# A change to a kernel

A Trainium2 kernel in Tile. Each change is traced through the code before it is run; then its result is given, and at the end why.

## The inputs

From the reference program:

~~~python
kernel_name = 'mk_adj_resnorm_d2_adj_256_610800'
def setup_inputs(seed: int = 0):
    np.random.seed(seed)
    _w = jnp.asarray
    def _rec_inputs():
        import jax
        import jax.numpy as jnp
        _gk = jax.random.key(seed)
        x = -0.0005207 + 1.001 * jax.random.normal(jax.random.fold_in(_gk, 1), (8, 2048, 256), jnp.float32)
        _a = jax.random.bernoulli(jax.random.fold_in(_gk, 2), 0.0078125, (2048, 2048))
        _a = jnp.logical_or(_a, jnp.swapaxes(_a, -1, -2))
        _a = jnp.logical_or(_a, jnp.eye(2048, dtype=bool))
        adj = _a.astype(jnp.int32)
        return x, adj
    x, adj = _rec_inputs()
    def _L0_gnn_setup():
        import jax, jax.numpy as jnp
        import numpy as np
        import math
        CHUNK = 256
        NUM_HEADS = 4
        EPS = 1e-05
        key = jax.random.key(seed)
        ks = jax.random.split(key, 12)
        B, N, F = (4, 2048, 256)
        x = jax.random.normal(ks[0], (B, N, F), dtype=jnp.float32)
        adj_matrix = jax.random.randint(ks[1], (N, N), 0, 2, dtype=jnp.int32)
        s = 1.0 / math.sqrt(F)
        Wq = jax.random.normal(ks[2], (F, F), dtype=jnp.float32) * s
        bq = jnp.zeros((F,), dtype=jnp.float32)
        Wk = jax.random.normal(ks[3], (F, F), dtype=jnp.float32) * s
        bk = jnp.zeros((F,), dtype=jnp.float32)
        Wv = jax.random.normal(ks[4], (F, F), dtype=jnp.float32) * s
        bv = jnp.zeros((F,), dtype=jnp.float32)
        Wo = jax.random.normal(ks[5], (F, F), dtype=jnp.float32) * s
        bo = jnp.zeros((F,), dtype=jnp.float32)
        gamma = jnp.ones((F,), dtype=jnp.float32)
        beta = jnp.zeros((F,), dtype=jnp.float32)
        return {'x': x, 'adj_matrix': adj_matrix, 'Wq': Wq, 'bq': bq, 'Wk': Wk, 'bk': bk, 'Wv': Wv, 'bv': bv, 'Wo': Wo, 'bo': bo, 'gamma': gamma, 'beta': beta}
    _L0_gnn_all = _L0_gnn_setup()
    _L0_gnn_in = {k: v for k, v in _L0_gnn_all.items() if k in ('Wq', 'bq', 'Wk', 'bk', 'Wv', 'bv', 'Wo', 'bo', 'gamma', 'beta', )}
    del _L0_gnn_all
    def _L1_gnn_setup():
        import jax, jax.numpy as jnp
        import numpy as np
        B, N, IN_F = (8, 1024, 256)
        N_H, D_F = (4, 64)
        NEG_SLOPE = 0.2
        key = jax.random.key(seed)
        k1, k2, k3, k4 = jax.random.split(key, 4)
        h = jax.random.normal(k1, (B, N, IN_F), dtype=jnp.float32)
        adj = jax.random.randint(k2, (N, N), 0, 2, dtype=jnp.int32)
        W = jax.random.normal(k3, (IN_F, N_H * D_F), dtype=jnp.float32) * IN_F ** (-0.5)
        a = jax.random.normal(k4, (N_H, 2 * D_F), dtype=jnp.float32) * D_F ** (-0.5)
        return {'h': h, 'adj': adj, 'W': W, 'a': a}
    _L1_gnn_all = _L1_gnn_setup()
    _L1_gnn_in = {k: v for k, v in _L1_gnn_all.items() if k in ('W', 'a', )}
    del _L1_gnn_all
    return {
        "x": x,
        "adj": adj,
        "L0_gnn_Wq": _L0_gnn_in["Wq"],
        "L0_gnn_bq": _L0_gnn_in["bq"],
        "L0_gnn_Wk": _L0_gnn_in["Wk"],
        "L0_gnn_bk": _L0_gnn_in["bk"],
        "L0_gnn_Wv": _L0_gnn_in["Wv"],
        "L0_gnn_bv": _L0_gnn_in["bv"],
        "L0_gnn_Wo": _L0_gnn_in["Wo"],
        "L0_gnn_bo": _L0_gnn_in["bo"],
        "L0_gnn_gamma": _L0_gnn_in["gamma"],
        "L0_gnn_beta": _L0_gnn_in["beta"],
        "L1_gnn_W": _L1_gnn_in["W"],
        "L1_gnn_a": _L1_gnn_in["a"],
    }
~~~

## The kernel

This version passes the check below. Parts that the changes do not touch are left out, as marked.

~~~python
from contextlib import ExitStack
import concourse.bass as bass
import concourse.tile as tile
from concourse import mybir
from concourse.masks import make_identity
from concourse._compat import with_exitstack
F32 = mybir.dt.float32
BF16 = mybir.dt.bfloat16
F8 = mybir.dt.float8e4
I32 = mybir.dt.int32
I8 = mybir.dt.int8
AF = mybir.ActivationFunctionType
ALU = mybir.AluOpType
AX = mybir.AxisListType
P = 128
CH = 512
@with_exitstack
def adj_resnorm_kernel(
    ctx: ExitStack,
    tc: tile.TileContext,
    x: bass.AP,
    adj: bass.AP,
# ... lines 23 to 36 left out
):
    nc = tc.nc
    B, N, F = x.shape
    H, D = a_src.shape
    NT = N // P
    NCH = N // CH
    KC = F // P
    HP = H // 2
    D1 = D + 1
    EPS = 1e-5
    SLOPE = 0.2
    CHUNK = 256
    NK = N // CHUNK
    KT = CHUNK // P
    QT = CH // P
    CLIP = 10.0 * 8.0
    FAR = 100.0
    BANKS = (8, 8)
    PIECES = (6, 5, 5)
    assert D == 64 and KC == HP and 2 * D == P and sum(BANKS) == NT
    ROOT_F = 16.0
    assert ROOT_F * ROOT_F == F
    SQ = 32
    QS = HP * NK
    HALVES = (slice(0, D), slice(D, P))
    WHOLE = (slice(0, P),)
    SLOTS = NCH * QS
    PAIRS = SLOTS // 2
    QP = QS // 2
    UNITS = [(m, h) for m in range(len(BANKS)) for h in range(H)]
    FIRST = [sum(BANKS[:m]) for m in range(len(BANKS))]
    TILES = len(UNITS) * NT
    STEP = TILES // SLOTS
    LATE = 10
    WIDE = max(BANKS)
    AHEAD_E = 5
    AHEAD_P = 8
    ROOMS_P = 5
    LAST = 4
    n_banks = WIDE // QT
    assert TILES == STEP * SLOTS and NT % 2 == 0 and all(n == WIDE for n in BANKS)
    consts = ctx.enter_context(tc.tile_pool(name="consts", bufs=1))
    big = ctx.enter_context(tc.tile_pool(name="big", bufs=1))
    prp = ctx.enter_context(tc.tile_pool(name="prp", bufs=6))
    ep = ctx.enter_context(tc.tile_pool(name="ep", bufs=3))
    slabs = ctx.enter_context(tc.tile_pool(name="slabs", bufs=2))
    edges = ctx.enter_context(tc.tile_pool(name="edges", bufs=6))
    blocks = ctx.enter_context(tc.tile_pool(name="blocks", bufs=2))
    small = ctx.enter_context(tc.tile_pool(name="small", bufs=2))
    psA = ctx.enter_context(tc.tile_pool(name="psA", bufs=1, space=bass.MemoryType.PSUM))
    psL = ctx.enter_context(tc.tile_pool(name="psL", bufs=1, space=bass.MemoryType.PSUM))
    ctx.enter_context(
        tc.manual_schedule(
            engines={
# ... lines 91 to 95 left out
            }
        )
    )
    turn_of, bank_of = [0], [0]
    def two_banks(shape, name):
        turn_of[0] = (turn_of[0] + 1) % 3
        return psA.tile(shape, F32, tag=f"psA{turn_of[0]}", name=name)
    def one_bank(shape, name, kind=F32):
        bank_of[0] ^= 1
        return psL.tile(shape, kind, tag=f"psL{bank_of[0]}", name=name)
    qT = big.tile([P, KC, N], F32, tag="qT", name="qT")
    kT = big.tile([P, KC, N], F32, tag="kT", name="kT")
    h1 = big.tile([P, NT, F], F32, tag="h1", name="h1")
    vaug = big.tile([P, NT, H, D1], F32, tag="vaug", name="vaug")
    clipD = [tc.dram_tile([P, NT, CH], I8, name=f"clipD{q}") for q in range(NCH)]
    edgeD = [tc.dram_tile([P, NT, n * P], F8, name=f"edgeD{m}") for m, n in enumerate(BANKS)]
    rowD = tc.dram_tile([B, H, N], F32, name="rowD")
    x1D = tc.dram_tile([B, N, F], F32, name="x1D")
    ctxD = tc.dram_tile([B, N, F], F32, name="ctxD")
    identb = consts.tile([P, P], BF16, tag="identb", name="identb")
    make_identity(nc, identb)
    identf = consts.tile([P, P], F32, tag="identf", name="identf")
    make_identity(nc, identf)
    def weights(ap, name):
        t = consts.tile([P, KC, F], F32, tag=name, name=name)
        nc.scalar.dma_start(out=t, in_=ap.rearrange("(c p) f -> p c f", p=P))
        return t
    def column(ap, name):
        t = consts.tile([P, KC], F32, tag=name, name=name)
        nc.scalar.dma_start(out=t, in_=ap.rearrange("(c p) -> p c", p=P))
        return t
    def row(ap, name):
        t = consts.tile([P, F], F32, tag=name, name=name)
        nc.scalar.dma_start(out=t, in_=ap.partition_broadcast(P))
        return t
    wk_sb = weights(wkT, "wk_sb")
    bk_sb = column(bk, "bk_sb")
# ... lines 133 to 140 left out
    w1_sb = consts.tile([P, KC, F + 2 * H], F32, tag="w1_sb", name="w1_sb")
    nc.scalar.dma_start(out=w1_sb[:, :, :F], in_=w1.rearrange("(c p) f -> p c f", p=P))
    nhalf = consts.tile([P, QT], F32, tag="nhalf", name="nhalf")
# ... lines 144 to 146 left out
    for a in (a_src, a_dst):
        a_sb = small.tile([P, F], F32, tag="acc", name="a_sb")
        nc.scalar.dma_start(out=a_sb, in_=a.rearrange("h d -> (h d)").partition_broadcast(P))
        aa.append(a_sb)
    def finish_constants():
        for k, a_sb in enumerate(aa):
            for c in range(KC):
                wa = small.tile([P, F], F32, tag="ee", name="wa")
# ... lines 155 to 175 left out
    def send():
        while outgoing:
            outgoing.pop(0)()
    pieces, slow = [], [False]
    def drip(n=1):
        while pieces and n:
            pieces.pop(0)[1]()
            n -= 1
    def post(key, transfer, dst, src):
        for k in range(QT):
            pieces.append((key, lambda k=k: transfer(out=dst(k), in_=src(k))))
        if not slow[0]:
            drip(len(pieces))
    def need(key):
        at = [k for k, piece in enumerate(pieces) if piece[0] == key]
        if at:
            drip(at[-1] + 1)
    class Masks:
        def __init__(self):
            self.pieces = [
                (QT * q + u, m) for q in range(NCH) for m in range(len(PIECES)) for u in range(QT)
            ]
            self.raw, self.bits, self.done = [], [], []
            self.next = 0
        def step(self):
            send()
            if self.next < len(self.pieces):
                t, m = self.pieces[self.next]
                n, j0 = PIECES[m], sum(PIECES[:m])
                araw = ep.tile([P, max(PIECES) * P], I32, tag="e", name="araw")
                nc.sync.dma_start(
                    out=araw[:, : n * P], in_=adj[t * P : (t + 1) * P, j0 * P : (j0 + n) * P]
                )
                self.raw.append((t, m, araw))
                self.next += 1
            if self.bits:
                t, m, ab = self.bits.pop(0)
                self.turn(t, m, ab)
            if len(self.raw) > 2 or (self.raw and self.next == len(self.pieces)):
                t, m, araw = self.raw.pop(0)
                w = PIECES[m] * P
                ab = small.tile([P, max(PIECES) * P], BF16, tag="srow", name="ab")
                nc.vector.tensor_scalar(ab[:, :w], araw[:, :w], 0, None, ALU.not_equal)
                self.bits.append((t, m, ab))
        def left(self):
            return self.next < len(self.pieces) or self.raw or self.bits
        def turn(self, t, m, ab):
# ... lines 223 to 226 left out
            clip = small.tile([P, max(PIECES), P], I8, tag="ee", name="clip")
            nc.vector.tensor_scalar(clip[:, :n], pm[:, :n], 2 * CLIP, -CLIP, ALU.mult, ALU.add)
            edge = edges.tile([P, max(PIECES), P], F8, tag="et", name="edge")
# ... lines 230 to 233 left out
            def stores():
                nc.sync.dma_start(
                    out=clipD[q][:, j0 : j0 + n, u * P : (u + 1) * P], in_=clip[:, :n]
                )
                nc.sync.dma_start(out=edgeD[mi][:, j0 : j0 + n, at : at + P], in_=edge[:, :n])
            outgoing.append(stores)
    def by_node(dram, b, g):
        return dram[b, g * CH : (g + 1) * CH, :].rearrange("(t p) f -> p t f", p=P)
    def load_x(b, g, name, t=None):
        if t is None:
            t = blocks.tile([P, QT, F], F32, tag="xb", name=name)
        at = by_node(x, b, g)
        post((name, b, g), nc.sync.dma_start, lambda k: t[:, k, :], lambda k: at[:, k, :])
        return t
    def load_squares(dst, src):
        for c in range(src.shape[1] // P):
            for a in range(P // SQ):
                f0 = c * P + a * SQ
                nc.sync.dma_start(
                    out=dst[a * SQ : (a + 1) * SQ, c, :].rearrange("r (k s) -> r k s", s=SQ),
                    in_=src[:, f0 : f0 + SQ].rearrange("(k r) s -> r k s", r=SQ),
                )
    def load_turned(dram, b, g, name, t=None):
        if t is None:
            t = blocks.tile([P, KC, CH], F32, tag="xb", name=name)
        load_squares(t, dram[b, g * CH : (g + 1) * CH, :])
        return t
    def turned_tile(name):
        if name == "xT":
            return prp.tile([P, KC, CH], F32, tag="pr", name=name)
        return blocks.tile([P, KC, CH], F32, tag="x1T", name=name, bufs=1)
    def turned(t, name):
        dst = turned_tile(name)
        nc.vector.transpose(dst.rearrange("p c n -> p (c n)"), t.rearrange("p c n -> p (c n)"))
        return dst
    idle = one_bank([P, P], "idle", BF16)
    def warm(n):
        for _ in range(n):
            nc.tensor.transpose(idle, identb, identb)
    def transposed(src, name, copy=nc.scalar.copy, first=False):
        dst = turned_tile(name)
        pt = two_banks([P, KC, CH], "pt")
# ... lines 276 to 289 left out
    def project(b, g):
        cols = slice(g * CH, (g + 1) * CH)
        st = {}
        def load():
            if b == 0:
                st["x"] = load_x(b, g, "xp")
            else:
                t = prp.tile([P, KC, CH], F32, tag="pr", name="xp") if g % 2 else None
                st["x"] = load_turned(x, b, g, "xp", t)
        def turn():
            if b:
                st["xT"] = turned(st["x"], "xT")
            else:
                st["xT"] = transposed(st["x"], "xT", nc.vector.tensor_copy, g == 0)
# ... lines 304 to 349 left out
    def load_slab(p):
        q, hp, c = where[2 * p]
        slab = slabs.tile([P, 2 * KT, CH], I8, tag="slab", name="slab")
        nc.sync.dma_start(out=slab, in_=clipD[q][:, KT * c : KT * (c + 2), :])
        slab_of[p] = slab
    def unit(s, u):
        q, hp, c = where[s]
# ... lines 357 to 370 left out
    def evict(s, u, ps):
# ... lines 372 to 377 left out
        else:
            pr = prp.tile([P, 2, CH], F32, tag="pr", name="pr")
# ... lines 380 to 389 left out
    def units_of(p):
        return [(s, u) for s in (2 * p, 2 * p + 1) for u in range(KT)]
    def burst(p):
        us = units_of(p)
        pss = [unit(*us[k]) for k in range(3)]
        evict(*us[0], pss[0])
        pss.append(unit(*us[3]))
        return list(zip(us, pss))[1:]
    def exps(s, u):
        pr = probs[s][u]
        nc.scalar.activation(pr, pr, AF.Exp, scale=0.125)
    def product(s):
        q, hp, c = where[s]
        raws[s] = small.tile([P, 2, QT, D1], F32, tag="raw", name="raw")
# ... lines 404 to 419 left out
    def normalize(s, engine=nc.gpsimd):
        q, hp, c = where[s]
        raw = raws.pop(s)
        del probs[s]
        rd = small.tile([P, 2, QT, 1], F32, tag="rd", name="rd")
        nc.vector.reciprocal(rd, raw[:, :, :, D:D1])
        if c == 0:
            accs[q, hp] = small.tile([P, QT, 2, D], F32, tag="acc", name="acc")
        accv = accs[q, hp].rearrange("p t k d -> p k t d")
        part = accv
        if c:
            part = small.tile([P, 2, QT, D], F32, tag="part", name="part", bufs=1)
        engine.tensor_mul(part, raw[:, :, :, :D], rd.to_broadcast([P, 2, QT, D]))
        if c:
            engine.tensor_add(accv, accv, part)
    sums = {}
    def send_context(b, q, hp):
        acc = accs.pop((q, hp))
        cols = slice(hp * P, (hp + 1) * P)
        nc.scalar.dma_start(
            out=by_node(ctxD, b, q)[:, :, cols], in_=acc.rearrange("p t k d -> p t (k d)")
        )
    def load_context(b, q, hp):
        t = small.tile([P, 1, CH], F32, tag="ctx", name="ctx", bufs=1)
        load_squares(t, ctxD[b, q * CH : (q + 1) * CH, hp * P : (hp + 1) * P])
        sums[q, hp] = t
    def turn_context(q, hp):
        nc.vector.transpose(qT[:, hp, q * CH : (q + 1) * CH], sums.pop((q, hp))[:, 0, :])
    def context(q, hp):
        acc = accs.pop((q, hp))
        pt = two_banks([P, CH], "pt")
        for i in range(QT):
            nc.tensor.transpose(
                pt[:, i * P : (i + 1) * P], acc[:, i].rearrange("p k d -> p (k d)"), identf
            )
        nc.scalar.copy(qT[:, hp, q * CH : (q + 1) * CH], pt)
    class Norm:
        def __init__(self, src, name):
            self.src, self.name = src, name
            self.mv = small.tile([P, QT, 2], F32, tag="mv", name="mv_" + name, bufs=3)
        def stats(self, ks, beside=False):
            sts = []
            for k in ks:
                st = small.tile([P, 6], F32, tag="st", name="st_" + self.name, bufs=4)
                nc.vector.bn_stats(st, self.src[:, k, :])
                sts.append(st)
            for k, st in zip(ks, sts):
                nc.vector.bn_aggr(self.mv[:, k, :], st)
            if ks[-1] == QT - 1:
                self.rs = small.tile([P, QT], F32, tag="rs", name="rs_" + self.name, bufs=3)
                self.off = small.tile([P, QT], F32, tag="off", name="off_" + self.name, bufs=3)
                engine = nc.gpsimd if beside else nc.vector
                engine.tensor_scalar(self.rs, self.mv[:, :, 1], EPS, None, ALU.add)
                engine.tensor_scalar(self.off, self.mv[:, :, 0], -1.0, None, ALU.mult)
                nc.gpsimd.tensor_tensor(self.rs, self.rs, nhalf, ALU.pow)
                nc.gpsimd.tensor_mul(self.off, self.off, self.rs)
        def sums(self, ks):
            for k in ks:
                junk = small.tile([P, F], BF16, tag="junk", name="junk", bufs=1)
                nc.scalar.activation(
                    junk,
                    self.src[:, k, :],
                    AF.Copy,
                    scale=-1.0 / (F * ROOT_F),
                    accum_out=self.mv[:, k, 0:1],
                )
        def squares(self, ks):
            for k in ks:
                junk = small.tile([P, F], BF16, tag="junk", name="junk", bufs=1)
                nc.scalar.activation(
                    junk,
                    self.src[:, k, :],
                    AF.Square,
                    scale=1.0 / ROOT_F,
                    bias=self.mv[:, k, 0:1],
                    accum_out=self.mv[:, k, 1:2],
                )
        def factors(self, engine=nc.vector):
            self.rs = small.tile([P, QT], F32, tag="rs", name="rs_" + self.name, bufs=3)
            self.off = small.tile([P, QT], F32, tag="off", name="off_" + self.name, bufs=3)
            engine.tensor_scalar(self.rs, self.mv[:, :, 1], EPS, None, ALU.add)
            engine.tensor_scalar(self.off, self.mv[:, :, 0], ROOT_F, None, ALU.mult)
            nc.gpsimd.tensor_tensor(self.rs, self.rs, nhalf, ALU.pow)
            nc.gpsimd.tensor_mul(self.off, self.off, self.rs)
        def apply(self, dst):
            for k in range(QT):
                nc.scalar.activation(
                    dst[:, k, :],
                    self.src[:, k, :],
                    AF.Identity,
                    bias=self.off[:, k : k + 1],
                    scale=self.rs[:, k : k + 1],
                )
    class Between:
        def __init__(self, b, g, sd, waug, room=None):
            self.b, self.g, self.sd, self.waug = b, g, sd, waug
            self.r = load_x(b, g, "xg", room)
            self.y = blocks.tile([P, QT, F], F32, tag="y", name="y")
        def bias(self):
            need(("xg", self.b, self.g))
            row = bo_sb.unsqueeze(1).to_broadcast([P, QT, F])
            nc.vector.tensor_add(self.r, self.r, row)
        def shift(self):
            row = beta_sb.unsqueeze(1).to_broadcast([P, QT, F])
            nc.vector.tensor_add(self.r, self.r, row)
        def output(self, us, parts=HALVES):
# ... lines 526 to 541 left out
            self.po = po
        def add(self, us):
            here = slice(us[0], us[0] + len(us))
            nc.vector.tensor_add(self.y[:, here, :], self.po, self.r[:, here, :])
            if us[0] == 0:
                self.a = Norm(self.y, "a")
        def scale(self):
            row = gamma_sb.unsqueeze(1).to_broadcast([P, QT, F])
            nc.vector.tensor_mul(self.y, self.y, row)
        def again(self):
            nc.vector.tensor_add(self.y, self.y, self.r)
            self.b2 = Norm(self.y, "b")
        def finish(self):
            self.b2.apply(self.y)
            nc.scalar.dma_start(out=by_node(x1D, self.b, self.g), in_=self.y)
        def load(self, t=None):
            self.t = load_turned(x1D, self.b, self.g, "x1t", t)
        def turn(self):
            self.x1T = turned(self.t, "x1T")
        def turn_all(self):
            self.x1T = transposed(self.y, "x1T")
        def values(self, us, parts=HALVES):
# ... lines 564 to 582 left out
    every = tuple(range(QT))
    FIRST_OF = {
# ... lines 585 to 588 left out
    MIDDLE_OF = {
# ... lines 590 to 594 left out
    FINALLY_OF = {
        4: lambda o: o.a.sums(every),
        5: lambda o: o.a.squares(every),
        6: lambda o: o.a.apply(o.y),
    }
    LAST_OF = {
# ... lines 601 to 603 left out
    NEXT_MIDDLE = {
        0: lambda o: o.again(),
        3: lambda o: o.b2.factors(),
        4: lambda o: o.load(),
        5: lambda o: o.turn(),
    }
    NEXT_FINALLY = {
        0: lambda o: o.b2.sums(every),
        1: lambda o: o.b2.squares(every),
        3: lambda o: o.finish(),
    }
    NEXT_LAST = {
# ... lines 616 to 618 left out
    def factors(b, sd, waug):
        s, d = sd[:, :H, :], sd[:, H:, :]
        top = small.tile([P, H], F32, tag="top", name="top")
        topb = top.unsqueeze(2).to_broadcast([P, H, NT])
        ed = small.tile([P, H, NT], F32, tag="ed", name="ed", bufs=1)
        gd = small.tile([P, H, NT], F32, tag="gd", name="gd")
        st = {}
        banks = one_bank if b + 1 < B else two_banks
        def most():
            nc.vector.tensor_reduce(top, d, AX.X, ALU.max)
            pt = banks([P, CH], "pt")
            nc.tensor.transpose(pt[:H, :P], top, identf)
            st["most"] = small.tile([H, 1], F32, tag="most", name="most")
            nc.vector.tensor_reduce(st["most"], pt[:H, :P], AX.X, ALU.max)
        def spread():
            pb = banks([P, CH], "pb")
            nc.tensor.matmul(
                pb[:, :H],
                lhsT=st["most"].to_broadcast([H, P]),
                rhs=identf[:H, :H],
                start=True,
                stop=True,
            )
            nc.vector.tensor_copy(top, pb[:, :H])
            nc.vector.tensor_add(s, s, topb)
            nc.vector.tensor_scalar(s, s, FAR, None, ALU.min)
            nc.scalar.activation(s, s, AF.Exp, scale=1.0 - SLOPE)
            nc.vector.tensor_sub(d, d, topb)
            nc.vector.tensor_scalar(d, d, -FAR, None, ALU.max)
            nc.scalar.activation(ed, d, AF.Exp)
            nc.scalar.activation(gd, d, AF.Exp, scale=SLOPE - 1.0)
        def rows():
            pr = banks([P, CH], "pr1")
            nc.tensor.transpose(pr[: H * NT, :P], s.rearrange("p h t -> p (h t)"), identf)
            flat = small.tile([H * NT, P], F32, tag="flat", name="flat", bufs=1)
            st["flat"] = flat
            nc.scalar.copy(flat, pr[: H * NT, :P])
            nc.scalar.dma_start(out=rowD[b].rearrange("h (t p) -> (h t) p", p=P), in_=flat)
            nc.gpsimd.tensor_copy(waug[:, :, :, D], ed.rearrange("p h t -> p t h"))
            for h in range(H if b + 1 < B else 1):
                weigh(h)
        def weigh(h):
            nc.gpsimd.tensor_mul(
                waug[:, :, h, :D],
                waug[:, :, h, :D],
                ed[:, h, :].unsqueeze(2).to_broadcast([P, NT, D]),
            )
        def first_row(dst):
            for t in range(WIDE):
                nc.tensor.matmul(
                    dst[:, t * P : (t + 1) * P],
                    lhsT=identf[: H * NT, t : t + 1].to_broadcast([H * NT, P]),
                    rhs=st["flat"],
                    start=True,
                    stop=True,
                )
        return gd, [most, spread, rows, weigh, first_row]
    class Layer1:
        def __init__(self, b, gd, waug):
            self.b, self.gd, self.waug = b, gd, waug
            self.made = self.used = 0
            self.rows, self.edge, self.e = {}, {}, {}
            self.tail, self.held = [], []
            self.room, self.extra = (ep, "e"), []
            self.alone = b == B - 1
            self.masks = {}
            self.begun, self.lifted = 0, {}
        def begin(self):
            if self.alone:
                self.load_masks(1)
            else:
                for k in range(AHEAD_E):
                    self.load_edge(k)
        def load_masks(self, m):
            pool, tag = ((big, "vaug"), (blocks, "waug"))[m]
            self.masks[m] = pool.tile([P, NT, WIDE * P], F8, tag=tag, name="et")
            if m == 0:
                for k in range(QT):
                    self.load_part(m, k)
        def load_part(self, m, k):
            js = slice(k * NT // QT, (k + 1) * NT // QT)
            nc.sync.dma_start(out=self.masks[m][:, js, :], in_=edgeD[m][:, js, :])
        def start(self, first_row=None):
            if not self.alone:
                self.load_row(0)
            else:
                self.lifted[0] = psA.tile([P, WIDE * P], F32, tag="psA0", name="rowp")
                first_row(self.lifted[0])
                self.rows[0] = psA.tile([P, WIDE * P], F32, tag="psA1", name="rowa")
                first_row(self.rows[0])
                self.ngd = small.tile([P, H, NT], F32, tag="ngd", name="ngd", bufs=1)
                nc.vector.tensor_scalar(self.ngd, self.gd, -1.0, None, ALU.mult)
        def load_row(self, n):
            if n < len(UNITS):
                m, h = UNITS[n]
                srow = small.tile([P, WIDE * P], F32, tag="srow", name="srow")
                i0, w = FIRST[m] * P, BANKS[m] * P
                row, c = rowD[self.b, h, i0 : i0 + w], w // QT
                post(
# ... lines 718 to 720 left out
                    lambda k: row[k * c : (k + 1) * c].partition_broadcast(P),
                )
                self.rows[n] = srow
        def lift(self, n):
            if n < len(UNITS):
                self.lifted[n] = psA.tile([P, WIDE * P], F32, tag=f"psA{n % 2}", name="rowp")
                nc.scalar.copy(self.lifted[n], self.rows[n])
        def load_edge(self, k):
            n, j = k // NT, k % NT
            if n < len(UNITS):
                m, _ = UNITS[n]
                et = edges.tile([P, WIDE * P], F8, tag="et", name="et")
                nc.sync.dma_start(out=et, in_=edgeD[m][:, j, :])
                self.edge[k] = et
        def mask(self, k):
            if self.alone:
                return self.masks[UNITS[k // NT][0]][:, k % NT, :]
            return self.edge.pop(k)
        def by_pool(self, k):
            return self.alone and k % 3 == 2 and k > 2
        def make_ahead(self, k):
            while self.begun < min(k + AHEAD_P + 1, TILES):
# ... lines 743 to 746 left out
                n, j = t // NT, t % NT
                _, h = UNITS[n]
                if t // 3 % ROOMS_P < 3:
                    e = ep.tile([P, WIDE * P], F32, tag="e", name="e")
                else:
                    e = blocks.tile([P, WIDE * P], F32, tag="y", name="e")
# ... lines 753 to 757 left out
        def make(self):
            if self.made == TILES:
                return
            k = self.made
            n, j = k // NT, k % NT
            _, h = UNITS[n]
            if j == (1 if self.alone else NT // 2):
                self.load_row(n + 1)
            self.made += 1
            if not self.alone:
                drip()
                if j == 0:
                    need(("row", self.b, n))
                self.load_edge(k + AHEAD_E)
                pool, tag = self.room
                if self.extra:
                    e = self.extra.pop(0)
                else:
                    e = pool.tile([P, WIDE * P], F32, tag=tag, name="e")
                row = self.rows[n]
            else:
                if j == NT // 2:
                    self.lift(n + 1)
                self.make_ahead(k)
                if self.by_pool(k):
                    return
                e = prp.tile([P, WIDE * P], F32, tag="pr", name="e")
                row = self.lifted[n]
            def like(t):
                return t if len(e.shape) == 2 else t.rearrange("p (c n) -> p c n", c=e.shape[1])
            nc.vector.scalar_tensor_tensor(
                e,
                like(row),
                self.gd[:, h, j : j + 1],
                like(self.mask(k)),
                op0=ALU.max,
                op1=ALU.mult,
            )
            self.e[k] = e
        def use(self):
            k = self.used
            n, j = k // NT, k % NT
            m, h = UNITS[n]
            if j == 0:
                if self.alone and n % 2:
                    pa = psA.tile([P, n_banks, CH], F32, tag="psA2", name="pa")
                    self.pa = [
                        pa[:, i, : QT * D1].rearrange("p (q d) -> p q d", d=D1)
                        for i in range(n_banks)
                    ]
                else:
                    self.pa = [
                        psL.tile([P, QT, D1], F32, tag=f"psL{i}", name="pa")
                        for i in range(n_banks)
                    ]
            e = self.e.pop(k)
            def block(e, i, z):
                if len(e.shape) == 2:
                    return e[:, i * P + z * D : i * P + (z + 1) * D]
                at = i % QT * P + z * D
                return e[:, i // QT, at : at + D]
            def products(e, j, tiles):
                for i in tiles:
                    for z in range(2):
                        nc.tensor.matmul(
                            self.pa[i // QT][z * D : (z + 1) * D, i % QT, :],
                            lhsT=block(e, i, z),
                            rhs=self.waug[:, j, h, :],
                            start=(j == 0 and i % QT == 0),
                            stop=(j == NT - 1 and i % QT == QT - 1),
                            skip_group_check=True,
                        )
            if self.alone and k >= TILES - LAST:
                products(e, j, range(QT))
                self.held.append((e, j))
                if k == TILES - 1:
                    for each in self.held:
                        products(*each, range(QT, BANKS[m]))
            else:
                products(e, j, range(BANKS[m]))
            self.used += 1
            if j == NT - 1 and not (self.b == B - 1 and n == len(UNITS) - 1):
                raw = small.tile([P, WIDE, D1], F32, tag="sums", name="sums", bufs=1)
                for i, pa in enumerate(self.pa):
                    nc.scalar.copy(raw[:, i * QT : (i + 1) * QT, :], pa)
                self.tail.append(self.close(n, raw, self.pa))
        def rest(self, steps):
            for _ in range(steps):
                if self.tail and next(self.tail[0], None) is None:
                    self.tail.pop(0)
        def close(self, u, raw, pas):
            m, h = UNITS[u]
            n = BANKS[m]
            wide = self.alone and u < len(UNITS) - 2
            if wide:
                yield 1
            dn = small.tile([P, n, 1], F32, tag="dn", name="dn")
            if self.alone:
                for i, pa in enumerate(pas):
                    k = slice(i * QT, (i + 1) * QT)
                    nc.vector.tensor_scalar(dn[:, k, :], pa[:, :, D:D1], 1e-30, None, ALU.max)
            else:
                nc.vector.tensor_scalar(dn, raw[:, :, D:D1], 1e-30, None, ALU.max)
            nc.vector.reciprocal(dn, dn)
            yield 1
            by_pool = self.alone or (self.b == B - 2 and u > len(UNITS) - 3)
            if by_pool:
                v = raw[:, :, :D]
                nc.gpsimd.tensor_mul(v, v, dn.to_broadcast([P, n, D]))
            for k in range(n):
                if k == n // 2:
                    yield 1
                if not by_pool:
                    v = raw[:, k, :D]
                    nc.scalar.activation(v, v, AF.Copy, scale=dn[:, k, :])
            yield 1
            ee = small.tile([P, n, D], F32, tag="ee", name="ee")
            hp = raw[:, :, :D]
            nc.scalar.activation(ee, hp, AF.Exp)
            nc.scalar.activation(hp, hp, AF.Relu)
            yield 1
            if wide:
                yield 1
            nc.vector.scalar_tensor_tensor(
                h1[:, FIRST[m] : FIRST[m] + n, h * D : (h + 1) * D],
                ee,
                1.0,
                hp,
                op0=ALU.min,
                op1=ALU.add,
            )
        def step(self):
            self.rest(1 + (len(self.tail) > 1))
            for _ in range(STEP):
                self.make()
                self.use()
    class Close:
        def __init__(self, b, g, home):
            self.b, self.g = b, g
            self.h = h1[:, QT * g : QT * (g + 1), :]
            if len(home) == 3:
                pool, tag, bufs = home
                self.x = pool.tile([P, QT, F], F32, tag=tag, name="x1g", bufs=bufs)
# ... lines 901 to 910 left out
            )
        def add(self, engine=nc.vector):
            need(("x1g", self.b, self.g))
            engine.tensor_add(self.h, self.h, self.x)
            self.n = Norm(self.h, "c")
        def finish(self):
            o = self.x
            self.n.apply(o)
            to = by_node(out, self.b, self.g)
            outgoing.append(
                lambda: post(
                    ("out", self.b, self.g),
                    nc.sync.dma_start,
                    lambda k: to[:, k, :],
                    lambda k: o[:, k, :],
                )
            )
        def add_most(self):
            f = slice(0, (H - 1) * D)
            nc.gpsimd.tensor_add(self.h[:, :, f], self.h[:, :, f], self.x[:, :, f])
        def last(self, pa):
            f = slice((H - 1) * D, F)
            dn = small.tile([P, QT, 1], F32, tag="dn", name="dn")
            nc.vector.tensor_scalar(dn, pa[:, :, D:D1], 1e-30, None, ALU.max)
            nc.vector.reciprocal(dn, dn)
            hh = small.tile([P, QT, D], F32, tag="raw", name="hh")
            nc.vector.tensor_mul(hh, pa[:, :, :D], dn.to_broadcast([P, QT, D]))
            ee = small.tile([P, QT, D], F32, tag="ee", name="ee")
            nc.scalar.activation(ee, hh, AF.Exp)
            hp = small.tile([P, QT, D], F32, tag="acc", name="hp")
            nc.vector.scalar_tensor_tensor(
                hp, hh, 0.0, self.x[:, :, f], op0=ALU.max, op1=ALU.add
            )
            yield 1
            nc.vector.scalar_tensor_tensor(
                self.h[:, :, f], ee, 1.0, hp, op0=ALU.min, op1=ALU.add
            )
            self.n = Norm(self.h, "c")
            self.n.stats(tuple(range(QT)))
            yield 1
            o = self.x
            to = by_node(out, self.b, self.g)
            for k in range(QT):
                rs, off = self.n.rs[:, k : k + 1], self.n.off[:, k : k + 1]
                src, dst = self.h[:, k, :], o[:, k, :]
                if k % 2:
                    nc.vector.tensor_scalar(dst, src, rs, off, ALU.mult, ALU.add)
                    nc.sync.dma_start(out=to[:, k - 1 : k + 1, :], in_=o[:, k - 1 : k + 1, :])
                else:
                    nc.scalar.activation(dst, src, AF.Identity, bias=off, scale=rs)
    HOME = (blocks, "xb", 2)
    HOME_Y = (blocks, "y", 2)
    class Closing:
        def __init__(self, b, table):
            self.b, self.table, self.of = b, table, {}
        def do(self, s, *kinds):
            for g, step, *more in self.table.get(s, ()):
                if step not in kinds:
                    continue
                if step == "load":
                    self.of[g] = Close(self.b, g, more if len(more) > 1 else more[0])
                elif step == "finish":
                    self.of[g].finish()
                elif step == "add":
                    self.of[g].add()
                elif step == "pool":
                    self.of[g].add(nc.gpsimd)
                elif step == "stats":
                    self.of[g].n.stats((0, 1, 2, 3), True)
                elif step == "most":
                    self.of[g].add_most()
                elif step == "sums":
                    self.of[g].n.sums((0, 1, 2, 3))
                elif step == "squares":
                    self.of[g].n.squares((0, 1, 2, 3))
                elif step == "factors":
                    self.of[g].n.factors()
# ... lines 988 to 991 left out
    for _ in range(2):
# ... lines 993 to 996 left out
        _, _, keys, values, queries = groups[g]
# ... lines 998 to 1018 left out
    CLOSING = {
# ... lines 1020 to 1033 left out
    CLOSING_EARLY = {
# ... lines 1035 to 1041 left out
    CLOSING_ALONE = {
# ... lines 1043 to 1050 left out
    ENDING = {
# ... lines 1052 to 1063 left out
    lower = None
    for b in range(B):
        waug = blocks.tile([P, NT, H, D1], F32, tag="waug", name="waug")
        sd = small.tile([P, 2 * H, NT], F32, tag="sd", name="sd", bufs=1)
# ... lines 1068 to 1073 left out
        group = before = None
        for p in range(PAIRS):
# ... lines 1076 to 1093 left out
            if not slow[0]:
                drip(len(pieces))
            def hook(now, later):
                if group and i in now:
                    now[i](group)
                if before and i in later:
                    later[i](before)
# ... lines 1101 to 1108 left out
            if ending:
                room = kT[:, 0, : QT * F].rearrange("p (t f) -> p t f", f=F)
                last = Between(b, NCH - 1, sd, waug, room)
            hook(FIRST_OF, {})
            if i == QP - 1 and q > 1:
                turn_context(q, 0)
# ... lines 1115 to 1127 left out
            else:
                if more:
                    evict(*waiting[1][0], waiting[1][1])
                    exps(*us[2])
                if not lower and masks.left():
                    masks.step()
            if ending:
                last.bias()
                lower.room = prp, "pr"
            hook(MIDDLE_OF, NEXT_MIDDLE)
            for each in closings:
                each.do(p, "add", "factors")
            if i == 2 and q:
                turn_context(q - 1, 1)
# ... lines 1142 to 1156 left out
            elif more:
                evict(*waiting[2][0], waiting[2][1])
                exps(*us[3])
                if lone:
                    lower.rest(1)
                    for _ in range(1 + (p == PAIRS - 3)):
                        lower.make()
            if i == 0 and q:
                send_context(b, q - 1, 1)
# ... lines 1166 to 1174 left out
                along.make()
                along.use()
            elif ending:
                lower.use()
                normalize(s0, nc.vector)
            else:
                normalize(s0)
                if not lower and masks.left() and (p < QP - 2 or p % 2 == 0):
                    masks.step()
            if p == PAIRS - 1 and not ending:
                turns[0].pop(0)()
                group.again()
            product(s1)
            if along and more:
                exps(*us[3])
            hook(LAST_OF, NEXT_LAST)
            hook(FINALLY_OF, NEXT_FINALLY)
            for each in closings:
                each.do(p, "sums", "squares", "finish")
        normalize(SLOTS - 1, nc.gpsimd if b + 1 < B else nc.vector)
        slow[0] = False
        send()
        before = group
        gd, fs = factors(b, sd, waug)
        group = None
        def begin():
            nonlocal group
            group = Between(b, NCH - 1, sd, waug) if b + 1 < B else last
        def ctx():
            context(NCH - 1, 1)
        coming = Layer1(b, gd, waug)
        spare.clear()
        parts = WHOLE if b + 1 < B else HALVES
        def start_next():
            for us, ps in burst(0):
                evict(*us, ps)
        def group_shift():
            group.shift()
        early = [
# ... lines 1214 to 1216 left out
            lambda: before.load(ep.tile([P, KC, CH], F32, tag="e", name="x1t") if b + 1 < B else None),
            lambda: before.turn(),
            lambda: before.values((0, 1), parts),
            lambda: before.values((2, 3), parts),
        ]
        steps = [
            lambda: group.bias(),
            lambda: group.output(every, parts),
            lambda: group.add(every),
            lambda: (group.shift(), group.a.stats(every)),
            lambda: group.a.apply(group.y),
            lambda: (group.scale(), group.again(), group.b2.stats(every)),
            lambda: group.finish(),
            lambda: group.turn_all(),
            lambda: group.values((0, 1), parts),
            lambda: group.values((2, 3), parts),
        ]
        if b + 1 < B:
            (k0, v0, q0), (l1, t1, k1, v1, q1), (l2, t2, k2, v2, q2), (l3, t3, k3, v3, q3) = turns
            rest = [lambda: lower.rest(1)] if lower else []
            order = [begin, early[0], *rest, l1, k0, ctx, early[2], v0, steps[0], *rest, steps[1], t1, l2, *rest]
            order += [q0, steps[2], early[3], steps[3], l3, k1, *rest, steps[4], v1, early[4], t2, q1]
            order += [steps[5], k2, steps[6], early[5], early[6], steps[7], coming.begin, v2, t3]
            order += [lambda: [load_slab(p) for p in range(2)], steps[8], steps[9]]
            order += [lambda: k3(fs[0]), fs[1], lambda: q2(fs[2]), coming.start, v3, start_next]
            order += [lambda: [exps(*us) for us in units_of(0)], q3, coming.make, coming.make]
        else:
            M, U, R = lower.make, lower.use, lambda: lower.rest(1)
            b2 = lambda: before.b2
            order = [begin, U, U, U, ctx, before.again, M, U, lambda: b2().sums(every), steps[1], M]
            order += [lambda: b2().squares(every), lambda: b2().factors(nc.gpsimd), steps[2]]
            order += [lambda: group.a.stats(every), U, U, U, early[2], M, U, M, U, steps[4], before.turn_all]
            order += [lambda: coming.load_masks(0), group_shift, M, U, early[5], early[6], steps[5]]
            order += [M, U, R, M, U, R, steps[6], M, U, M, steps[7], U, R, M, M, steps[8], R, M, U, R, M, M]
            order += [steps[9], U, U, fs[0], U, fs[1], fs[2], U, lambda: coming.start(fs[4])]
            assert sum(p is U for p in order) + 1 == LATE * STEP
            assert sum(p is M for p in order) + 2 + 5 >= LATE * STEP
        for piece in order:
            send()
            piece()
        send()
        undone = lower.tail if lower else []
        lower = coming
        if b + 1 == B:
            lower.begin()
        lower.tail += undone
    closing, ending = Closing(B - 2, CLOSING_ALONE), Closing(B - 1, ENDING)
    weigh = fs[3]
    lower.rest(4)
    for _ in range(STEP):
        lower.make()
    for s in range(SLOTS):
        send()
        lower.step()
        if s % QT == 1 and s // QT + 1 < H:
            weigh(s // QT + 1)
        if s % 2 and 14 < s < 14 + 2 * QT:
            lower.load_part(1, (s - 14) // 2)
        for each in (closing, ending):
            each.do(s, "load", "pool", "stats", "most", "finish")
    send()
    ends = [ending.of[2 + k].last(pa) for k, pa in enumerate(lower.pa)]
    for _ in range(3):
        for end in ends:
            next(end, None)
def kernel(**inputs):
    import numpy as np
    import concourse.bacc as bacc
    from concourse.bass_utils import run_bass_kernel_spmd
    def pick(name):
        return np.asarray(inputs[name])
    D = pick("L1_gnn_a").shape[1] // 2
    given = {
        "x": pick("x"),
        "adj": pick("adj"),
        "wqT": pick("L0_gnn_Wq").T,
        "bq": pick("L0_gnn_bq"),
        "wkT": pick("L0_gnn_Wk").T,
        "bk": pick("L0_gnn_bk"),
        "wvT": pick("L0_gnn_Wv").T,
        "bv": pick("L0_gnn_bv"),
        "woT": pick("L0_gnn_Wo").T,
        "bo": pick("L0_gnn_bo"),
        "gamma": pick("L0_gnn_gamma"),
        "beta": pick("L0_gnn_beta"),
        "w1": pick("L1_gnn_W"),
        "a_src": pick("L1_gnn_a")[:, :D],
        "a_dst": pick("L1_gnn_a")[:, D:],
    }
    nc = bacc.Bacc("TRN2", target_bir_lowering=False, num_devices=1)
    arrays, args = {}, []
    for name, a in given.items():
        a = np.ascontiguousarray(a)
        arrays[f"in_{name}_dram"] = a
        args.append(
            nc.dram_tensor(f"in_{name}_dram", a.shape, mybir.dt.from_np(a.dtype), kind="ExternalInput").ap()
        )
    o = nc.dram_tensor("out_0_dram", given["x"].shape, F32, kind="ExternalOutput").ap()
    with tile.TileContext(nc) as tc:
        adj_resnorm_kernel(tc, *args, o)
    r = run_bass_kernel_spmd(nc, [arrays], core_ids=[0])
    return r.results[0]["out_0_dram"]
~~~

## The check

Each version is built for the chip and then run in the instruction-level simulator with its race detector on. The run must end, and the outputs must be finite and agree with the reference within bounds. A version can fail by a data race, a semaphore race, a deadlock, NaN or inf, wrong values, a read of memory that it has not written, or a refusal by the build. The simulator fills memory that was never written with NaN and refuses most reads of bytes that still belong to an earlier tile. Tile gives a tile its slot at its first write; tiles of one tag take their slots in the order in which the code first writes them, while other ready work may be reordered; a deadlock over slots is found when the kernel is built.

## Change 1, to the kernel above

~~~diff
--- before.py
+++ after.py
@@ -72,7 +72,7 @@
     AHEAD_E = 5
     AHEAD_P = 8
     ROOMS_P = 5
-    LAST = 4
+    LAST = 6
     n_banks = WIDE // QT
     assert TILES == STEP * SLOTS and NT % 2 == 0 and all(n == WIDE for n in BANKS)
     consts = ctx.enter_context(tc.tile_pool(name="consts", bufs=1))
@@ -96,10 +96,10 @@
             }
         )
     )
-    turn_of, bank_of = [0], [0]
+    turn_of, bank_of, turns_of = [0], [0], [0, 1, 2]
     def two_banks(shape, name):
-        turn_of[0] = (turn_of[0] + 1) % 3
-        return psA.tile(shape, F32, tag=f"psA{turn_of[0]}", name=name)
+        turn_of[0] = (turn_of[0] + 1) % len(turns_of)
+        return psA.tile(shape, F32, tag=f"psA{turns_of[turn_of[0]]}", name=name)
     def one_bank(shape, name, kind=F32):
         bank_of[0] ^= 1
         return psL.tile(shape, kind, tag=f"psL{bank_of[0]}", name=name)
@@ -623,7 +623,7 @@
         ed = small.tile([P, H, NT], F32, tag="ed", name="ed", bufs=1)
         gd = small.tile([P, H, NT], F32, tag="gd", name="gd")
         st = {}
-        banks = one_bank if b + 1 < B else two_banks
+        banks = one_bank
         def most():
             nc.vector.tensor_reduce(top, d, AX.X, ALU.max)
             pt = banks([P, CH], "pt")
@@ -799,7 +799,7 @@
             n, j = k // NT, k % NT
             m, h = UNITS[n]
             if j == 0:
-                if self.alone and n % 2:
+                if self.alone and n % 2 == 0:
                     pa = psA.tile([P, n_banks, CH], F32, tag="psA2", name="pa")
                     self.pa = [
                         pa[:, i, : QT * D1].rearrange("p (q d) -> p q d", d=D1)
@@ -871,21 +871,28 @@
                     v = raw[:, k, :D]
                     nc.scalar.activation(v, v, AF.Copy, scale=dn[:, k, :])
             yield 1
-            ee = small.tile([P, n, D], F32, tag="ee", name="ee")
             hp = raw[:, :, :D]
-            nc.scalar.activation(ee, hp, AF.Exp)
+            if self.alone:
+                ees = [pa[:, :, :D] for pa in pas]
+            else:
+                ees = [small.tile([P, n, D], F32, tag="ee", name="ee")]
+            c = n // len(ees)
+            for i, ee in enumerate(ees):
+                nc.scalar.activation(ee, hp[:, i * c : (i + 1) * c, :], AF.Exp)
             nc.scalar.activation(hp, hp, AF.Relu)
             yield 1
             if wide:
                 yield 1
-            nc.vector.scalar_tensor_tensor(
-                h1[:, FIRST[m] : FIRST[m] + n, h * D : (h + 1) * D],
-                ee,
-                1.0,
-                hp,
-                op0=ALU.min,
-                op1=ALU.add,
-            )
+            for i, ee in enumerate(ees):
+                k = i * c
+                nc.vector.scalar_tensor_tensor(
+                    h1[:, FIRST[m] + k : FIRST[m] + k + c, h * D : (h + 1) * D],
+                    ee,
+                    1.0,
+                    hp[:, k : k + c, :],
+                    op0=ALU.min,
+                    op1=ALU.add,
+                )
         def step(self):
             self.rest(1 + (len(self.tail) > 1))
             for _ in range(STEP):
@@ -1134,7 +1141,8 @@
             if ending:
                 last.bias()
                 lower.room = prp, "pr"
-            hook(MIDDLE_OF, NEXT_MIDDLE)
+            else:
+                hook(MIDDLE_OF, NEXT_MIDDLE)
             for each in closings:
                 each.do(p, "add", "factors")
             if i == 2 and q:
@@ -1175,6 +1183,7 @@
                 along.make()
                 along.use()
             elif ending:
+                turns_of.remove(2)
                 lower.use()
                 normalize(s0, nc.vector)
             else:
@@ -1243,12 +1252,13 @@
         else:
             M, U, R = lower.make, lower.use, lambda: lower.rest(1)
             b2 = lambda: before.b2
-            order = [begin, U, U, U, ctx, before.again, M, U, lambda: b2().sums(every), steps[1], M]
+            order = [begin, U, U, U, ctx, before.scale, before.again, M, U]
+            order += [lambda: b2().sums(every), steps[1]]
             order += [lambda: b2().squares(every), lambda: b2().factors(nc.gpsimd), steps[2]]
-            order += [lambda: group.a.stats(every), U, U, U, early[2], M, U, M, U, steps[4], before.turn_all]
+            order += [lambda: group.a.stats(every), M, U, U, U, early[2], M, U, M, U, steps[4], before.turn_all]
             order += [lambda: coming.load_masks(0), group_shift, M, U, early[5], early[6], steps[5]]
             order += [M, U, R, M, U, R, steps[6], M, U, M, steps[7], U, R, M, M, steps[8], R, M, U, R, M, M]
-            order += [steps[9], U, U, fs[0], U, fs[1], fs[2], U, lambda: coming.start(fs[4])]
+            order += [steps[9], U, U, fs[0], U, fs[1], U, fs[2], lambda: coming.start(fs[4])]
             assert sum(p is U for p in order) + 1 == LATE * STEP
             assert sum(p is M for p in order) + 2 + 5 >= LATE * STEP
         for piece in order:
@@ -1276,9 +1286,8 @@
             each.do(s, "load", "pool", "stats", "most", "finish")
     send()
     ends = [ending.of[2 + k].last(pa) for k, pa in enumerate(lower.pa)]
-    for _ in range(3):
-        for end in ends:
-            next(end, None)
+    for k in (0, 0, 1, 1, 0, 1):
+        next(ends[k], None)
 def kernel(**inputs):
     import numpy as np
     import concourse.bacc as bacc
~~~

### Trace

1. The hunks in order.
   - `LAST` 4→6: more `e` tiles are held for the second half of the last unit.
   - `two_banks`: picks its tag through `turns_of` (psA0, psA1, psA2).
   - `factors`: `banks = one_bank` for every batch, so in the last batch `pt`, `pb` and `pr1` move from psA* to psL0/psL1.
   - `use`: in the alone layer, even units accumulate in psA2 and odd units in psL0/psL1.
   - `close`: in the alone layer, `ee` is the accumulator's own PSUM, per bank, and the final op is split by bank.
   - `ending`: the `MIDDLE` hook is skipped and `turns_of.remove(2)` is added.
   - Last batch's `order`: `before.scale` is added, one `M` is moved, and a `U` now stands before `fs[2]`.
   - The `ends` generators are advanced in the order 0,0,1,1,0,1.

2. Constants. `NT` = 16, `NCH` = 4, `QS` = 2·8 = 16, `SLOTS` = 64, `UNITS` = 2·4 = 8, `TILES` = 128, `STEP` = 2, `QP` = 8. psA has three tags of 4 KiB, two banks each. psL has two tags of one bank each. That is 8 banks, all of PSUM, with one slot per tag.

3. `LAST` = 6. Held tiles are k = 122..127. `by_pool` is true for 122 and 125 (k % 3 == 2): 122//3 = 40 and 125//3 = 41, modulo 5 give 0 and 1, so both live in `ep` "e" with 3 slots. 123, 124, 126 and 127 take four of the six `prp` slots. No later `e` is made after 127. Held products follow on PE in the same queue, bank 1's `start` came at j = 0, and `stop` comes with the last held (j = 15). The count fits.

4. `two_banks`. If `turn_of[0]` is 2 at the removal, the next call gives (2+1) % 2 = 1, which indexes psA1. Would `remove(2)` run twice? The definition of `ending` lies in left-out lines. The branch that builds `last` and `if p == PAIRS - 1 and not ending` suggest one pair of the last batch, and no printed line shows a second trip.

5. Skipped `MIDDLE` hook. At the last pair i = 7, and `NEXT_MIDDLE` has keys 0, 3, 4, 5 only. `MIDDLE_OF` is left out. `FINALLY_OF` applies the first norm at 6, and the added `before.scale` precedes `before.again`, which is the right place for a scale. Since gamma is ones and beta and `bo` are zeros, a missing or doubled scale would not alter values.

6. `close` in the alone layer. `nc.scalar.activation(ee, ...)` writes fp32 to PSUM, and the Trainium skill allows ScalarE four-byte writes there. `scalar_tensor_tensor` then has one PSUM input (`ee`) and one SBUF input (`hp`), within VectorE's limit of one PSUM tensor input. `dn` reads column `D` before the overwrite of columns `:D`, and `raw` was copied earlier in `use`. Shapes: `n` = 8, two pas, `c` = 4, each [128, 4, 64]. The accumulator of unit n now lives through its close, about seven `rest` calls, while unit n+1 takes 8 steps on the other set. Unit n+2 then finds it free.

7. Counting `U` and `M` in the new `order`. U: 3, then 1, then 3, 1, 1, then 1, then 11th to 15th in the long line, then U, U, U, U: 19 in total, and 19 + 1 = 20 = `LATE * STEP`. M: 1, 3, 1, then 9: 14, and 14 + 7 = 21 ≥ 20. Both asserts hold.

8. `factors` in the last batch. Here `lower` is the layer of batch B−2, with `alone` False, so every unit's accumulator is `psL.tile([P, QT, D1], F32, tag=f"psL{i}", name="pa")`, both psL tags. Is that layer done when `fs[0]` runs? The tail ends `U, U, fs[0], U, fs[1], U, fs[2]`, so two `U` remain. After the order, `lower = coming` keeps only the old tail, and unit 7 joins the tail only at j = 15, that is k = 127. A 129th `use` would fail on `self.e.pop`. So the last `U` must be k = 127, and at `fs[0]` exactly 126 tiles are used.

9. Hence at `fs[0]` unit 7's two `pa` tiles hold k = 112..125 and still await k = 126 and 127, then `nc.scalar.copy(raw...)`. `most` now does `pt = banks([P, CH], "pt")` with tag psL0 or psL1, whichever parity, and writes it with `nc.tensor.transpose(pt[:H, :P], top, identf)`. Both slots are owned. The slot is released only after all accessors of `pa`, the matmuls of k = 126 and 127 among them.

10. On PE, the transpose is written before the matmuls of those two `U`. Its wait needs matmuls behind it in the same engine's stream. Could the scheduler move the two `U` ahead? The kernel runs under `tc.manual_schedule(engines={...})`, whose entries (lines 91 to 95) are left out; a manual schedule that names TensorE would keep the written order. Then the cycle is closed: transpose waits for release of `pa`, release waits for k = 127's matmuls, which wait behind the transpose. The former `two_banks` for the last batch used psA, which `lower` did not own. For earlier batches `order` has no `U`, so `one_bank` there meets a finished layer.

11. `spread` has the same shape: `pb` takes the other psL tag with one `U` still to come. Only `rows` (`fs[2]`) follows the last `U`.

12. Unit 0 of the alone layer takes psA2 while `start` takes psA0 and psA1. With tag 2 removed, `two_banks` no longer rotates into psA2, so this part fits. In the final loop, `ends[0]` and `ends[1]` each advance three times, as before.

13. Weighing. The new PSUM reads and writes in `close` are legal, and the counts fit. The fault is the psL slot in `most`, requested while unit 7's accumulators still need two more matmul groups that are written later on the same engine. It is certain if TensorE's written order is kept. Only a scheduler free to pull both `U` ahead would avoid it. The forecast is a deadlock over slots, found at build time.

Verdict before the run: it deadlocks (chance of passing: 21 in 100).

### Result

The version deadlocked.

~~~text
DeadlockException: Deadlock detected!
Tile pt_55574 (needed by I-55575, InstMatmult from kernel.py::630) is waiting for a slot of tag 'psL1' of pool 'psL' (bufs=1); all of that tag's slots are held by pa_55136.
If the tiles on a line above must be live at the same time, raise bufs= for their tag or give some of them another tag.
  line 1324, in kernel: with tile.TileContext(nc) as tc:
~~~

## Trying a fix

Steps 8 to 10 found this fault. The message's `pt_55574`, waiting on `psL1`, is likely the `pt` of `most`; `pa_55136` is then unit 7's accumulator, whose last two `U` come later. The change's `banks = one_bank` set it off; `pb` in step 11 needs the same mend.

~~~diff
--- before.py
+++ after.py
@@ -624,5 +624,5 @@
         gd = small.tile([P, H, NT], F32, tag="gd", name="gd")
         st = {}
-        banks = one_bank
+        banks = one_bank if b + 1 < B else two_banks
         def most():
             nc.vector.tensor_reduce(top, d, AX.X, ALU.max)
~~~

In the last batch `pt`, `pb` and `pr1` rotate through psA0 and psA1, which unit 7 does not own. Each is read out before `start` asks for `rowp` and `rowa`, and psA2 stays free for unit 0. A wide close takes seven rests within eight steps, so unit n+2 finds its banks free. The six held tiles and the left-out `ENDING` and `MIDDLE_OF` tables remain the risk, since the deadlock hid everything after it. Chance of passing: 82 in 100.

The patched version passed the check.

The run confirms that the deadlock is gone and that nothing behind it fails the check; the patched version was not run on a chip. The patch cures the fault. It gives up one line of the change, the move of the last batch's `pt`, `pb` and `pr1` to psL, and keeps the other hunks. Another place to mend is `order`, where `fs[0]` could follow the last `U`; no run tested that.

## Why change 1 failed

The rule, that a tag's slot returns only after all accessors of its tile, comes from Tile. With one slot per tag, a temporary that asks for the slot must not stand ahead of matmuls of the holder in TensorE's kept order.

Before the change two things protected these lines: in the last batch the temporaries went to psA, where the non-alone layer has no accumulators, and in the earlier batches the order has no `U`.

On a chip. The build stops while the instructions are being ordered, so no program exists and nothing reaches a chip.

On a chip. The build stops while the instructions are being ordered, so no program exists and nothing reaches a chip.

The trace in hindsight. Steps 8 to 10 decided it, and their conclusions hold: unit 7's `pa` tiles own both psL tags while two `U` are still to come, and `most` asks for one of them. One detail of step 8 is false: a 129th `use` would have k = 128 and n = 8, and would fail at `m, h = UNITS[n]`, which has eight entries, before it reached `self.e.pop(k)`. That the last `U` is k = 127 stands.

Step 10 rested on the left-out schedule entries for TensorE keeping written order; the reported deadlock settles that the two `U` were not pulled ahead. The message's line 630, counted from the hunk at line 623, is the `nc.tensor.transpose` in `most`, so `pt_55574` is that `pt`. Which psL tag `most` gets, left open in step 9, the message gives as psL1. Step 11's wait for `pb` was not reached in the failing build, and in the patched version `pb` goes to psA.

Steps 4 and 5 rested on left-out lines for when `ending` holds and what `MIDDLE_OF` does. The patched version keeps `turns_of.remove(2)` and the skipped hook, and it passed.

To carry over. When a tile moves to another tag, list which tiles hold that tag's slots at its first write. If they hold all of them, at least one must be able to finish its remaining accesses without waiting for the new tile, either for its data or behind its write on an engine that keeps written order. Here two remaining `use` calls on the same engine closed the cycle.
